# A change to a kernel

A Trainium2 kernel in raw Bass for eight cores. Each change is traced through the code before it is run; then its result is given, and at the end why.

## The inputs

From the reference program:

~~~python
kernel_name = 'mk_macaron_d1_jaxref_1024_885aa4'
def setup_inputs(seed: int = 0):
    np.random.seed(seed)
    _w = jnp.asarray
    def _L0_attn_setup():
        import jax, jax.numpy as jnp
        import numpy as np
        D_MODEL = 1024
        D_STATE = 64
        EPS = 1e-05
        key = jax.random.key(seed)
        ks = jax.random.split(key, 10)
        B, L, M, S = (4, 4096, D_MODEL, D_STATE)
        s = 0.02
        return {'x': jax.random.normal(ks[0], (B, L, M), jnp.float32), 'A_log': jax.random.normal(ks[1], (1, 1, S), jnp.float32), 'Dmat': jax.random.normal(ks[2], (S, M), jnp.float32) * s, 'W_in': jax.random.normal(ks[3], (2 * M, M), jnp.float32) * s, 'b_in': jnp.zeros((2 * M,), jnp.float32), 'W_xp': jax.random.normal(ks[4], (S, M), jnp.float32) * s, 'b_xp': jnp.zeros((S,), jnp.float32), 'W_out': jax.random.normal(ks[5], (M, M), jnp.float32) * s, 'b_out': jnp.zeros((M,), jnp.float32), 'gamma': jnp.ones((M,), jnp.float32), 'beta': jnp.zeros((M,), jnp.float32)}
    _L0_attn_in = _L0_attn_setup()
    def _L0_ffn_setup():
        import jax, jax.numpy as jnp
        import numpy as np
        CAPACITY_FACTOR = 1.0
        def _route(token_inputs, Wg, capacity):
            dt = token_inputs.dtype
            logits = jnp.einsum('bnd,de->bne', token_inputs, Wg)
            gates = jax.nn.softmax(logits, axis=-1)
            expert_idx = jnp.argmax(gates, axis=-1)
            mask = jax.nn.one_hot(expert_idx, Wg.shape[1], dtype=dt)
            gate = jnp.sum(gates * mask, axis=-1)
            pos = jnp.cumsum(mask, axis=1) * mask - mask
            keep = mask * (pos < capacity).astype(dt)
            pos_oh = jax.nn.one_hot(pos.astype(jnp.int32), capacity, dtype=dt)
            dispatch = keep[..., None] * pos_oh
            combine = dispatch * gate[:, :, None, None]
            return (dispatch, combine)
        key = jax.random.key(seed)
        k1, k2, k3, k4 = jax.random.split(key, 4)
        B, N, D, E, H = (8, 2048, 1024, 8, 4096)
        return {'token_inputs': jax.random.normal(k1, (B, N, D), dtype=jnp.float32), 'Wg': jax.random.normal(k2, (D, E), dtype=jnp.float32) * 0.02, 'W1': jax.random.normal(k3, (E, D, H), dtype=jnp.float32) * 0.02, 'W2': jax.random.normal(k4, (E, H, D), dtype=jnp.float32) * 0.02}
    _L0_ffn_in = _L0_ffn_setup()
    _d = {
        "L0_attn_x": _L0_attn_in["x"],
        "L0_attn_A_log": _L0_attn_in["A_log"],
        "L0_attn_Dmat": _L0_attn_in["Dmat"],
        "L0_attn_W_in": _L0_attn_in["W_in"],
        "L0_attn_b_in": _L0_attn_in["b_in"],
        "L0_attn_W_xp": _L0_attn_in["W_xp"],
        "L0_attn_b_xp": _L0_attn_in["b_xp"],
        "L0_attn_W_out": _L0_attn_in["W_out"],
        "L0_attn_b_out": _L0_attn_in["b_out"],
        "L0_attn_gamma": _L0_attn_in["gamma"],
        "L0_attn_beta": _L0_attn_in["beta"],
        "L0_ffn_Wg": _L0_ffn_in["Wg"],
        "L0_ffn_W1": _L0_ffn_in["W1"],
        "L0_ffn_W2": _L0_ffn_in["W2"],
    }
    _x0 = _d["L0_attn_x"]
    _d["L0_attn_x"] = jax.random.normal(jax.random.fold_in(jax.random.key(seed), 1), (1, 16384, 1024), dtype=_x0.dtype)
    del _x0
    return _d
~~~

## The kernel

This version passes the check below. Parts that the changes do not touch are left out, as marked.

~~~python
import numpy as np
from contextlib import ExitStack
import concourse.bass as bass
import concourse.mybir as mybir
from concourse.bass_utils import run_bass_kernel_spmd
from concourse.bass_core_rust import IndirectOffsetOnAxis
F32 = mybir.dt.float32
BF16 = mybir.dt.bfloat16
U32 = mybir.dt.uint32
I32 = mybir.dt.int32
AF = mybir.ActivationFunctionType
ALU = mybir.AluOpType
AX = mybir.AxisListType
N_TOK = 16384
D = 1024
H = 4096
E = 8
CAP = N_TOK // E
NT = N_TOK // 128
NCH = N_TOK // 512
NQ = N_TOK // 512
NCORES = 8
SLICE_OF = (7, 6, 1, 0, 5, 4, 3, 2)
OWN = 28
EPS = 1e-5
# ... lines 26 to 29 left out
MAGIC = float(0x5F3759DF)
NXS = 144
CST = {}
CST_W = 0
# ... lines 34 to 38 left out
def yrow(gq):
    return 128 + (gq % 4) * 4096 + (gq // 4) * 512
def build():
    nc = bass.Bass("TRN2", target_bir_lowering=False, dynamic_dma_scratch_size=8192)
    def din(name, shape, dt=F32):
        return nc.dram_tensor(name, shape, dt, kind="ExternalInput").ap()
    def dram(name, shape, dt):
        return nc.dram_tensor(name, shape, dt).ap()
# ... lines 47 to 62 left out
    out_d = nc.dram_tensor("out", [CAP, D], F32, kind="ExternalOutput").ap()
# ... lines 64 to 71 left out
    with ExitStack() as ctx:
        base = 8448
        KB = 1024
        def at(name, shape, dt, off):
            return nc.alloc_sbuf_tensor_at(name, shape, dt, offset=base + off)
# ... lines 77 to 79 left out
        XGT = [at(f"XGT{i}", [128, 4096], BF16, (160 + 8 * i) * KB) for i in range(2)]
        XG = [at(f"XG{i}", [128, D], F32, (176 + 4 * i) * KB) for i in range(2)]
        XNB = [at(f"XNB{i}", [128, D], BF16, (184 + 2 * i) * KB) for i in range(2)]
        YO = [at(f"YO{i}", [128, D], BF16, (188 + 2 * i) * KB) for i in range(2)]
        XS = at("XS", [128, D], F32, 192 * KB)
        BETB = at("BETB", [128, D], F32, 196 * KB)
        Y1G = [at(f"Y1G{i}", [128, D], BF16, (200 + 2 * i) * KB) for i in range(2)]
        LOG = at("LOG", [128, 1024], F32, 204 * KB)
        pofs = [208 * KB]
        def small(name, w, dt=F32):
            n = w * (2 if dt == BF16 else 4)
            n = (n + 31) // 32 * 32
            t = at(name, [128, w], dt, pofs[0])
            pofs[0] += n
            return t
        CS_ = small("CST", CST_W)
        MX1 = small("MX1", NT)
        KG = small("KG", NT)
        SLOT = small("SLOT", NT, U32)
        SUTB = small("SUTB", 128, BF16)
        ONESB = small("ONESB", 128, BF16)
        IDB = small("IDB", 128, BF16)
        WGCB = small("WGCB", 256, BF16)
        GB = small("GB", 256, BF16)
        IDQ = [small(f"IDQ{i}", 4, U32) for i in range(2)]
        BN = small("BN", 12)
        MV = small("MV", 2)
        CAR = [small(f"CAR{i}", 8) for i in range(2)]
        BINPP = small("BINPP", 16)
        HBIN = small("HBIN", 16)
        AA = small("AA", 1)
        BXPM = small("BXPM", 32)
        BW = small("BW", 8)
        rT = [small(f"rT{i}", 4) for i in range(6)]
        rE = [small(f"rE{i}", 32) for i in range(3)]
        OHB = small("OHB", 32, BF16)
        assert base + pofs[0] <= 229368, base + pofs[0] - 229368
        XT = [at(f"XT{i}", [128, 4096], F32, (64 + 16 * i) * KB) for i in range(4)]
        SQ = at("SQ", [128, 384], F32, 128 * KB)
        WGC32 = at("WGC32", [128, 256], F32, 130 * KB)
        WGT = at("WGT", [128, 64], F32, 131 * KB)
        LGS1 = [at(f"LGS1_{i}", [128, 512], F32, (132 + 2 * i) * KB) for i in range(2)]
        TOKID = at("TOKID", [128, 128], U32, 136 * KB)
        SCI = at("SCI", [128, NT], U32, 137 * KB + 512)
        CSN = at("CSN", [128, 8], F32, 137 * KB)
        MVX = at("MVX", [128, 2 * NT], F32, 200 * KB)
        RSD = at("RSD", [128, NT], F32, 201 * KB)
        rN = [at(f"rN{i}", [128, NT], F32, 201 * KB + 512 * (i + 1)) for i in range(3)]
        WINT = at("WINT", [128, 8 * 2048], BF16, 0)
        WST = [at(f"WST{i}", [128, 2048], F32, (32 + 8 * i) * KB) for i in range(4)]
        WOUTN = at("WOUTN", [128, 8 * 1024], BF16, 32 * KB)
        WOUTT = at("WOUTT", [128, 8 * 1024], BF16, 48 * KB)
        X1 = [at("X1_0", [128, D], F32, 192 * KB), at("X1_1", [128, D], F32, 196 * KB)]
        XP = at("XP", [128, 8 * 512], BF16, 64 * KB)
        ZT = [at(f"ZT{i}", [128, 8 * 512], BF16, (72 + 8 * i) * KB) for i in range(2)]
        YS = at("YS", [128, 8 * 512], BF16, 88 * KB)
        US = [at(f"US{i}", [64, 512], F32, (96 + 2 * i) * KB) for i in range(2)]
        HF = [at(f"HF{i}", [64, 512], F32, (100 + 2 * i) * KB) for i in range(2)]
        HB = at("HB", [64, 512], BF16, 104 * KB)
        WXPT = at("WXPT", [128, 512], BF16, 105 * KB)
        LGS3 = at("LGS3", [128, 512], F32, 106 * KB)
        DMATB = at("DMATB", [64, D], BF16, 108 * KB)
        X1R = [at(f"X1R{i}", [128, D], F32, (110 + 4 * i) * KB) for i in range(2)]
        X2 = [at(f"X2_{i}", [128, D], F32, (118 + 4 * i) * KB) for i in range(2)]
        XN3 = at("XN3", [128, 16 * D], BF16, 128 * KB)
        l4 = 204 * KB
        CSC = at("CSC", [128, NT], F32, l4)
        FW = at("FW", [128, 8], F32, l4 + 512)
        VAR1 = at("VAR1", [128, 4], F32, l4 + 544)
        MUT = at("MUT", [128, 4], F32, l4 + 3968)
        S1 = at("S1", [128, 16], F32, l4 + 576)
        NS2 = at("NS2", [128, 16], F32, l4 + 640)
        RSD3 = at("RSD3", [128, 16], F32, l4 + 704)
        PT2 = at("PT2", [128, 16], F32, l4 + 768)
        KEPT2 = at("KEPT2", [128, 16], F32, l4 + 832)
        MX2 = at("MX2", [128, 16], F32, l4 + 896)
        LOG2 = at("LOG2", [128, 128], F32, l4 + 1024)
        OH2 = at("OH2", [128, 128], F32, l4 + 1536)
        CB = at("CB", [128, 8], F32, l4 + 2048)
# ... lines 159 to 163 left out
        IDXW = at("IDXW", [128, 56], U32, l4 + 3712)
        EXPJ = at("EXPJ", [128, 8], F32, l4 + 3936)
        BOUTB = at("BOUTB", [128, D], F32, 188 * KB)
        H2 = at("H2", [128, 32 * 256], BF16, 128 * KB)
        XR = XNB
# ... lines 169 to 171 left out
        PH = [ctx.enter_context(nc.psum_tensor(f"PH{i}", [128, 512], F32)) for i in range(2)]
        PT = [ctx.enter_context(nc.psum_tensor(f"PT{i}", [128, 512], F32)) for i in range(2)]
        PY = [ctx.enter_context(nc.psum_tensor(f"PY{i}", [128, 1024], F32)) for i in range(2)]
        PU = PY[0][:, 0:512]
        PL = PY[0][:, 512:1024]
        PHD = [PY[1][:, 0:512], PY[1][:, 512:1024]]
        def cst(name):
            a, b = CST[name]
            return CS_[:, a:b]
        def sem(name):
            return ctx.enter_context(nc.semaphore(name))
# ... lines 183 to 200 left out
        s_xn = sem("s_xn")
# ... lines 202 to 230 left out
        s_st1 = sem("s_st1")
# ... lines 232 to 251 left out
        s_xn3 = sem("s_xn3")
# ... lines 253 to 273 left out
        def _(sp):
# ... lines 275 to 282 left out
            sp.dma_start(out=BETB[:], in_=betb_d[:]).then_inc(s_betb, 16)
            sp.wait_ge(s_ids, 16 * NT)
            for g in range(2):
                sp.dma_start(out=IDQ[g][:],
# ... lines 287 to 289 left out
            for g in range(NQ):
                if g + 2 < NQ:
                    sp.wait_ge(s_xn, 4 * (g + 1))
                    sp.dma_start(out=IDQ[g % 2][:],
                                 in_=idt[yrow(g + 2):yrow(g + 2) + 512, :]
                                 .rearrange("(p j) o -> p (j o)", j=4)).then_inc(s_idq[g % 2], 16)
                if g < 24:
                    for _ in range(6):
                        if nxs >= 1:
                            sp.wait_ge(s_xsd, nxs)
                        src = xp_d[nxs * 128:(nxs + 1) * 128, :] if nxs < NT else \
                            win_d[(nxs - NT) * 128:(nxs - NT + 1) * 128, :]
                        sp.dma_start(out=XS[:], in_=src).then_inc(s_xs, 16)
                        nxs += 1
                if g == NQ - 1:
                    for t in range(2):
                        sp.wait_ge(s_xn, NT + t)
                        sp.dma_start(out=XG[t][:], in_=xp_d[t * 128:(t + 1) * 128, :]
                                     ).then_inc(s_x1ld[t], 16)
                    for dc in range(4):
                        sp.wait_ge(s_h, (NQ - 1) * 32 + 4 * (4 + dc + 1))
                        sp.wait_ge(s_c1[4 + dc], 16 * E)
                        sp.dma_start(out=WST[dc][:], in_=wint_d[:, dc * 2048:(dc + 1) * 2048]
# ... lines 313 to 317 left out
                for ps in range(2):
                    n = 2 * g + ps
                    for i in range(2):
                        yq = y1d[yrow(g):yrow(g) + 512, :].rearrange("(p j) d -> j p d", j=4)
                        sp.wait_ge(s_ye[i], n + 1)
                        sp.dma_start(out=yq[2 * ps + i], in_=YO[i][:]).then_inc(s_yst[i], 16)
                    if g == NQ - 1 and ps == 0:
                        for dc in range(4, 8):
# ... lines 326 to 329 left out
            def x_load(i):
                sp.wait_ge(s_x1, i - 1)
                sp.dma_start(out=XG[i % 2][:], in_=xp_d[i * 128:(i + 1) * 128, :]
                             ).then_inc(s_x1ld[i % 2], 16)
            def x1o_store(i):
                o = i - 4 * OWN
                sp.wait_ge(s_x1, i + 1)
                sp.dma_start(out=x1o[o * 128:(o + 1) * 128, :], in_=X1[i % 2][:]
                             ).then_inc(s_x1o[i % 2], 16)
            def x1r_load(o):
                sp.wait_ge(s_x1o[o % 2], 16 * (o // 2 + 1))
                if o >= 2:
                    sp.wait_ge(s_x2, 2 * (o - 2) + 2)
                sp.dma_start(out=X1R[o % 2][:], in_=x1o[o * 128:(o + 1) * 128, :]
                             ).then_inc(s_x1r[o % 2], 16)
            def x2_store(o):
                sp.wait_ge(s_x2, 2 * o + 2)
                sp.dma_start(out=x2o[o * 128:(o + 1) * 128, :], in_=X2[o % 2][:]
                             ).then_inc(s_x2st[o % 2], 16)
# ... lines 349 to 385 left out
            def xr_load(k):
                if k >= 2:
                    sp.wait_ge(s_t5, k - 1)
                sp.dma_start(out=XR[k % 2][:], in_=xg2[k * 128:(k + 1) * 128, :]
                             ).then_inc(s_xr[k % 2], 16)
            def v1_load(j, hb):
                if j == 0:
                    sp.wait_ge(s_p, 16 * NCH)
                    sp.wait_ge(s_yy, 32)
                else:
                    sp.wait_ge(s_h5, (j - 1) * 32 + 4 * (hb + 1))
                sp.dma_start(out=W1[hb][:], in_=w1b[(j * 8 + hb) * 128:(j * 8 + hb + 1) * 128, :]
                             ).then_inc(s_c1[hb], 16)
            def v2_load(j, hb):
                if j == 0:
                    sp.wait_ge(s_xn3, 16)
                    sp.wait_ge(s_rb, NCH)
                    sp.wait_ge(s_x2st[0], 16 * 8)
                    sp.wait_ge(s_x2st[1], 16 * 8)
                elif hb < 7:
                    sp.wait_ge(s_v2f, (j - 1) * 7 + hb + 1)
                else:
                    sp.wait_ge(s_y5, j)
                sp.dma_start(out=W2[hb][:], in_=w2b[(j * 8 + hb) * 128:(j * 8 + hb + 1) * 128, :]
                             ).then_inc(s_c2[hb], 16)
# ... lines 411 to 445 left out
        def _(g):
# ... lines 447 to 453 left out
            g.reg_mov(b_wrow, E * 1024 - 1)
            g.iota(TOKID[:], [[128, NT]], base=0, channel_multiplier=1).then_inc(s_tok, 1)
            g.dma_start(out=y1d[0:128, :], in_=zro_d[:]).then_inc(s_zpad, 16)
            g.dma_start(out=y2d[R2:R2 + 128, :], in_=zro_d[:]).then_inc(s_zpad, 16)
# ... lines 458 to 471 left out
            def gather(k):
                q = k // 4
                g.wait_ge(s_idq[q % 2], 16 * (q // 2 + 1))
                if k >= 2:
                    g.wait_ge(s_xn, k - 1)
                g.indirect_dma_start(out=XG[k % 2][:], out_offset=None, in_=xp_d[:],
                                     in_offset=IndirectOffsetOnAxis(IDQ[q % 2][:, k % 4:k % 4 + 1], 0),
                                     bounds_check=b_pad, oob_is_err=False
                                     ).then_inc(s_xg[k % 2], 16)
# ... lines 481 to 536 left out
            def add_bout(o):
                g.wait_ge(s_x1a, o + 1)
                g.tensor_tensor(X1R[o % 2][:], X1R[o % 2][:], BOUTB[:], ALU.add).then_inc(s_x1s, 1)
# ... lines 540 to 556 left out
            g.wait_ge(s_zx2, 16 * (R2 // 128))
            g.wait_ge(s_xn3, 16)
            for o in range(16):
                g.indirect_dma_start(out=xg2[:],
# ... lines 561 to 592 left out
        def _(t):
# ... lines 594 to 605 left out
            def rank(PX, n_pre):
                for tt in range(n_pre):
                    for u in range(tt + 1):
                        t.matmul(PX[:, tt * 8:tt * 8 + 8], SUTB[:] if u == tt else ONESB[:],
                                 OHB[:, u * 8:u * 8 + 8], start=(u == 0), stop=(u == tt))
                for u in range(4):
                    mm = t.matmul(PX[:, 32:40], ONESB[:], OHB[:, u * 8:u * 8 + 8],
                                  start=(u == 0), stop=(u == 3))
                return mm
# ... lines 615 to 640 left out
            def transpose(k):
                t.wait_ge(s_xn, k + 1)
                if k < NT:
                    pt = PT[k % 2]
                    if k >= 2:
                        t.wait_ge(s_xgt, k - 1)
                    else:
                        t.wait_ge(s_slot, NCH)
                else:
                    pt = PT[0]
                    t.wait_ge(s_xgt, k)
                pb = pt[:].bitcast(BF16)
                for dc in range(8):
                    mm = t.transpose(pb[:, dc * 128:(dc + 1) * 128],
                                     XNB[k % 2][:, dc * 128:(dc + 1) * 128], IDB[:])
                mm.then_inc(s_tp, 1)
            for k in range(4):
                transpose(k)
            for gq in range(NQ):
# ... lines 660 to 675 left out
                for ps in range(2):
# ... lines 677 to 697 left out
                    mm.then_inc(s_y, 1)
            t.wait_ge(s_g, 32 * NQ)
            t.wait_ge(s_win, 8)
            t.wait_ge(s_p3w, 32)
            t.wait_ge(s_ye[0], 64)
            t.wait_ge(s_ye[1], 64)
            def proj(c, ft):
                r = c * 16 + ft
                if r >= 2:
                    t.wait_ge(s_pj, r - 1)
                for dc in range(8):
                    mm = t.matmul(PH[r % 2][:],
                                  WINT[:, dc * 2048 + ft * 128:dc * 2048 + (ft + 1) * 128],
                                  XGT[c % 2][:, dc * 512:(dc + 1) * 512],
                                  start=(dc == 0), stop=(dc == 7))
                mm.then_inc(s_p, 1)
            def umm(c, ft):
                t.wait_ge(s_pj, c * 16 + ft + 1)
                if ft == 0 and c >= 1:
                    t.wait_ge(s_u, c)
                return t.matmul(PU[0:64, :], WXPT[:, ft * 64:(ft + 1) * 64],
                                XP[:, ft * 512:(ft + 1) * 512], start=(ft == 0), stop=(ft == 7))
# ... lines 720 to 733 left out
            for c in range(NCH + 1):
                prev = c - 1
                if c < NCH:
                    t.wait_ge(s_xgt, 4 * (NQ + c + 1))
                for ft in range(8):
                    if c < NCH:
# ... lines 740 to 742 left out
                    if c >= 1:
                        m = prev * 8 + ft
                        if ft == 0:
                            t.wait_ge(s_hb, c)
                            if prev > OWN:
                                t.wait_ge(s_x2, 8 * (prev - OWN))
                        if m >= 2:
                            t.wait_ge(s_ys, m - 1)
# ... lines 751 to 767 left out
                for ft in range(8, 16):
                    if c < NCH:
                        proj(c, ft)
                        if ft == 8:
                            umm(c, 7).then_inc(s_pu, 1)
                        if ft % 2 == 1 and c + 1 < NCH:
                            transpose(4 * (NQ + c + 1) + (ft - 9) // 2)
                        if c == 0 and ft == 10:
                            t.wait_ge(s_won, 16)
                            for mc in range(8):
                                for n in range(8):
                                    mm = t.matmul(PT[1][:, mc * 8:mc * 8 + 8],
                                                  WOUTN[:, n * 1024 + mc * 128:
                                                        n * 1024 + (mc + 1) * 128],
# ... lines 782 to 784 left out
                    if c >= 1:
# ... lines 786 to 796 left out
                        if ft == 15:
                            t.wait_ge(s_oh2, c)
                            rank(PT[1], 4 if prev >= OWN else 0).then_inc(s_px2, 1)
            def transpose5(k):
                t.wait_ge(s_xr[k % 2], 16 * (k // 2 + 1))
                if k >= 2:
                    t.wait_ge(s_xt5, k - 1)
                else:
                    t.wait_ge(s_rb, NCH)
                pb = PT[k % 2][:].bitcast(BF16)
                for dc in range(8):
                    mm = t.transpose(pb[:, dc * 128:(dc + 1) * 128],
                                     XR[k % 2][:, dc * 128:(dc + 1) * 128], IDB[:])
                mm.then_inc(s_t5, 1)
# ... lines 811 to 855 left out
        def _(s):
# ... lines 857 to 860 left out
            for c in range(NCH):
# ... lines 862 to 864 left out
                s.activation(LGS1[c % 2][:], PH[c % 2][:], AF.Copy).then_inc(s_lgs1, 1)
            def xgt_evict(k):
                gq, j = k // 4, k % 4
                s.wait_ge(s_tp, k + 1)
                pb = (PT[k % 2] if k < NT else PT[0])[:].bitcast(BF16)
                s.activation(XGT[gq % 2][:].rearrange("p (c t) -> p c t", t=512)
                             [:, :, j * 128:(j + 1) * 128],
                             pb.rearrange("p (c t) -> p c t", t=128), AF.Copy).then_inc(s_xgt, 1)
# ... lines 873 to 906 left out
            s.wait_ge(s_c2[5], 16 * E)
            def x1s(o):
                s.wait_ge(s_x1r[o % 2], 16 * (o // 2 + 1))
                s.wait_ge(s_st1, OWN + o // 4 + 1)
                s.activation(X1R[o % 2][:], X1R[o % 2][:], AF.Identity, scale=S1[:, o:o + 1],
                             bias=NS2[:, o:o + 1]).then_inc(s_x1a, 1)
            for c in range(NCH + 1):
                prev = c - 1
                ow = 4 * (prev - OWN)
                for ft in range(8):
# ... lines 917 to 926 left out
                for ft in range(8, 16):
                    if c < NCH:
# ... lines 929 to 938 left out
                            s.activation(US[c % 2][:], PU[0:64, :], AF.Identity,
                                         scale=cst("MSK")[0:64, c:c + 1],
                                         bias=BXPM[0:64, c:c + 1]).then_inc(s_u, 1)
                        if ft % 2 == 1 and c + 1 < NCH:
                            xgt_evict(4 * (NQ + c + 1) + (ft - 9) // 2)
                    if c >= 1 and ft == 10:
                        s.wait_ge(s_pl, c)
                        if c >= 2:
# ... lines 947 to 983 left out
        def _(v):
            nd = [0]
            def fin(ins):
                nd[0] += 1
                ins.then_inc(s_dv, 1)
            def fence():
                v.wait_ge(s_dv, nd[0])
            def e3(ap, n=4):
                return ap.rearrange("p (t e) -> p t e", e=8)
            def b_e(ap, n):
                return ap.unsqueeze(2).broadcast_to([128, n, 8])
            def b_t(ap, n):
                return ap.unsqueeze(1).broadcast_to([128, n, 8])
            def rsqrt(out, w, y, a):
                fin(v.tensor_scalar(a.bitcast(I32), w.bitcast(I32), 1, None, ALU.logical_shift_right))
                fence()
                fin(v.tensor_scalar(y.bitcast(I32), a.bitcast(I32), -1.0, MAGIC, ALU.mult, ALU.add))
                for it in range(3):
                    fence()
                    fin(v.tensor_tensor(a, y, y, ALU.mult))
                    fence()
                    fin(v.scalar_tensor_tensor(a, a, -0.5, w, ALU.mult, ALU.mult))
                    fence()
                    fin(v.scalar_tensor_tensor(out if it == 2 else y, a, 1.5, y, ALU.add, ALU.mult))
            v.wait_ge(s_cst, 16)
            v.wait_ge(s_sq, 16)
            fin(v.memset(WGC32[:], 0.0))
# ... lines 1011 to 1031 left out
            v.wait_ge(s_pre, 3)
            v.tensor_copy(BN[:, 0:1], BW[:, 0:1]).then_inc(s_pre, 1)
            ioe = e3(cst("IOE8"))
            def pick(L3, mx, moff):
                v.tensor_reduce(mx, L3, AX.X, ALU.max).then_inc(s_dv, 1)
                nd[0] += 1
                fence()
                fin(v.tensor_tensor(e3(rE[1][:]), L3, b_e(mx, 4), ALU.is_equal))
                fence()
                fin(v.tensor_tensor(e3(rE[1][:]), e3(rE[1][:]), ioe, ALU.mult))
                fence()
                fin(v.tensor_reduce(rT[0][:], e3(rE[1][:]), AX.X, ALU.min))
                fence()
                fin(v.tensor_scalar(rT[0][:], rT[0][:], moff, None, ALU.add))
                fence()
# ... lines 1047 to 1090 left out
            def stats(x):
                fin(v.bn_stats(BN[:, 0:6], x[:, 0:512]))
                fin(v.bn_stats(BN[:, 6:12], x[:, 512:1024]))
                fence()
            def x_tile(k):
                v.wait_ge(s_xg[k % 2], 16 * (k // 2 + 1))
                stats(XG[k % 2])
                fin(v.bn_aggr(MV[:], BN[:]))
                fence()
                fin(v.tensor_scalar(rT[0][:, 0:1], MV[:, 1:2], EPS, None, ALU.add))
                fence()
                rsqrt(rT[3][:, 0:1], rT[0][:, 0:1], rT[1][:, 0:1], rT[2][:, 0:1])
                fence()
                if k >= 2:
                    v.wait_ge(s_tp, k - 1)
                v.tensor_scalar(XNB[k % 2][:], XG[k % 2][:], MV[:, 0:1], rT[3][:, 0:1],
                                ALU.subtract, ALU.mult).then_inc(s_xn, 1)
                v.wait_ge(s_xn, k + 1)
            def c_x1(i):
                v.wait_ge(s_x1ld[i % 2], 16 * (i // 2 + 1))
                v.wait_ge(s_y1g[i % 2], 16 * (i // 2 + 1))
                if i - 2 >= 4 * OWN:
                    v.wait_ge(s_x1o[i % 2], 16 * ((i - 2 - 4 * OWN) // 2 + 1))
                v.scalar_tensor_tensor(X1[i % 2][:], Y1G[i % 2][:], KG[:, i:i + 1], XG[i % 2][:],
                                       ALU.mult, ALU.add).then_inc(s_x1, 1)
            def c_stats(i):
                v.wait_ge(s_x1, i + 1)
                stats(X1[i % 2])
            def c_chain(i):
                j = i % 4
                fin(v.bn_aggr(MV[:], BN[:]))
                fence()
                fin(v.tensor_copy(VAR1[:, j:j + 1], MV[:, 1:2]))
                fin(v.tensor_copy(MUT[:, j:j + 1], MV[:, 0:1]))
                fin(v.tensor_scalar(FW[:, 4 + j:5 + j], MV[:, 1:2], 1.0 + EPS, EPS * EPS,
                                    ALU.mult, ALU.add))
                fence()
                rsqrt(FW[:, j:j + 1], FW[:, 4 + j:5 + j], rT[4][:, 0:1], rT[5][:, 0:1])
                fence()
            def c_norm(i):
                k = NT + i
                v.wait_ge(s_tp, k - 1)
                v.tensor_scalar(XNB[k % 2][:], X1[i % 2][:], MV[:, 0:1], FW[:, i % 4:i % 4 + 1],
                                ALU.subtract, ALU.mult).then_inc(s_xn, 1)
                v.wait_ge(s_xn, k + 1)
            def c_tile(i):
                c_x1(i)
                c_stats(i)
                c_chain(i)
                c_norm(i)
            def c_fin(c):
                fin(v.tensor_scalar(rT[4][:], VAR1[:], EPS, None, ALU.add))
                fence()
                rsqrt(rT[3][:], rT[4][:], rT[5][:], rT[2][:])
                fence()
                fin(v.tensor_tensor(rT[2][:], FW[:, 4:8], FW[:, 0:4], ALU.mult))
                fence()
                last = v.scalar_tensor_tensor(CSC[:, c * 4:c * 4 + 4], rT[3][:], 1.0, rT[2][:],
                                              ALU.add, ALU.mult)
                if c >= OWN:
                    fin(last)
                    o = 4 * (c - OWN)
                    fin(v.tensor_scalar(S1[:, o:o + 4], rT[3][:], 1.0, None, ALU.add))
                    last = v.scalar_tensor_tensor(NS2[:, o:o + 4], MUT[:], -1.0, rT[3][:],
                                                  ALU.mult, ALU.mult)
                last.then_inc(s_st1, 1)
                v.wait_ge(s_st1, c + 1)
                fence()
            for k in range(4):
                x_tile(k)
            nxs = 0
            for gq in range(NQ):
                if gq < 24:
                    for _ in range(6):
                        v.wait_ge(s_xs, 16 * (nxs + 1))
                        if nxs < NT:
                            v.bn_stats(BN[:, 0:6], XS[:, 0:512]).then_inc(s_dv, 1)
                            nd[0] += 1
                            v.bn_stats(BN[:, 6:12], XS[:, 512:1024]).then_inc(s_xsd, 1)
                            fence()
                            v.wait_ge(s_xsd, nxs + 1)
# ... lines 1172 to 1181 left out
                if gq == 24:
# ... lines 1183 to 1191 left out
                    fence()
                    v.tensor_tensor(L8, L8, b_e(RSD[:], NT), ALU.mult).then_inc(s_kgi, 1)
                if gq == 27:
                    v.wait_ge(s_kge, 1)
# ... lines 1196 to 1200 left out
                                           ).then_inc(s_kge, 1)
                    v.wait_ge(s_kge, 2)
                for ps in range(2):
                    for i in range(2):
                        k = 4 * (gq + 1) + 2 * ps + i
                        if k < NT:
                            x_tile(k)
                        else:
                            c_tile(k - NT)
                    n = 2 * gq + ps
                    if gq == NQ - 1:
                        for dc in range(4 * ps, 4 * ps + 4):
                            v.wait_ge(s_wst[dc % 4], 16 * (dc // 4 + 1))
                            if dc == 0:
# ... lines 1215 to 1220 left out
                    if n >= 1:
                        v.wait_ge(s_yst[0], 16 * n)
                    v.tensor_copy(YO[0][:], PY[0][:]).then_inc(s_ye[0], 1)
            c_fin(0)
            v.wait_ge(s_aa, 2)
            v.wait_ge(s_c2[3], 16 * E)
            fin(v.memset(CAR[0][:], 0.0))
            fence()
            def x2_tile(o):
                for sub in range(2):
                    n = 2 * o + sub
                    v.wait_ge(s_yy, n + 1)
                    if sub == 0:
                        v.wait_ge(s_x1s, o + 1)
                        if o >= 2:
                            v.wait_ge(s_x2st[o % 2], 16 * (o // 2))
                        else:
                            v.wait_ge(s_c2[6], 16 * E)
                            v.wait_ge(s_c2[7], 16 * E)
                    v.tensor_tensor(X2[o % 2][:, sub * 512:(sub + 1) * 512], PHD[sub],
                                    X1R[o % 2][:, sub * 512:(sub + 1) * 512], ALU.add
                                    ).then_inc(s_x2, 1)
                v.wait_ge(s_x2, 2 * o + 2)
                stats(X2[o % 2])
                fin(v.bn_aggr(MV[:], BN[:]))
                fence()
                fin(v.tensor_scalar(rT[4][:, 0:1], MV[:, 1:2], EPS, None, ALU.add))
                fence()
                rsqrt(RSD3[:, o:o + 1], rT[4][:, 0:1], rT[5][:, 0:1], rT[2][:, 0:1])
                fence()
                v.tensor_scalar(XN3[:, o * D:(o + 1) * D], X2[o % 2][:], MV[:, 0:1],
                                RSD3[:, o:o + 1], ALU.subtract, ALU.mult).then_inc(s_xn3, 1)
                v.wait_ge(s_xn3, o + 1)
            def route_a(cc):
                own = cc >= OWN
                o = 4 * (cc - OWN)
                v.wait_ge(s_lt, cc + 1)
                pl = PT[1][:, 0:64].rearrange("p (t e) -> p t e", e=16)
                L3 = e3(LOG2[:, o * 8:o * 8 + 32] if own else rE[0][:])
                mx = MX2[:, o:o + 4] if own else rT[1][:]
                fin(v.tensor_tensor(L3, pl[:, :, 0:8], b_e(CSC[:, cc * 4:cc * 4 + 4], 4), ALU.mult))
                fence()
                fin(v.tensor_tensor(L3, L3, pl[:, :, 8:16], ALU.add))
                fence()
                fin(v.tensor_tensor(L3, L3, b_t(BW[:], 4), ALU.add))
                fence()
                pick(L3, mx, cst("MOFF")[:, cc:cc + 1])
                if own:
                    fin(v.tensor_tensor(e3(OH2[:, o * 8:o * 8 + 32]), ioe, b_e(rT[0][:], 4),
                                        ALU.is_equal))
                v.tensor_tensor(e3(OHB[:]), ioe, b_e(rT[0][:], 4), ALU.is_equal).then_inc(s_oh2, 1)
                v.wait_ge(s_oh2, cc + 1)
                fence()
            def route_b(cc):
                own = cc >= OWN
                o = 4 * (cc - OWN)
                v.wait_ge(s_px2, cc + 1)
                if own:
                    if cc == OWN:
                        fin(v.tensor_copy(CB[:], CAR[cc % 2][:]))
                    fin(v.tensor_tensor(e3(rE[2][:]), e3(PT[1][:, 0:32]), b_t(CAR[cc % 2][:], 4),
                                        ALU.add))
                    fence()
                    fin(v.tensor_tensor(rE[2][:], rE[2][:], OH2[:, o * 8:o * 8 + 32], ALU.mult))
                    fence()
                    fin(v.tensor_reduce(PT2[:, o:o + 4], e3(rE[2][:]), AX.X, ALU.add))
                    fence()
                    fin(v.tensor_scalar(KEPT2[:, o:o + 4], PT2[:, o:o + 4], float(CAP), None,
                                        ALU.is_lt))
                v.tensor_tensor(CAR[(cc + 1) % 2][:], CAR[cc % 2][:], PT[1][:, 32:40], ALU.add
                                ).then_inc(s_rb, 1)
                v.wait_ge(s_rb, cc + 1)
                fence()
            for c in range(NCH + 1):
# ... lines 1295 to 1298 left out
                for mc in range(8):
                    if c >= 1:
# ... lines 1301 to 1304 left out
                        if mc == 0 and c >= 2:
                            v.wait_ge(s_pl, c - 1)
                            if prev > OWN:
                                v.wait_ge(s_yy, 8 * (prev - OWN))
                        v.scalar_tensor_tensor(YS[:, mc * 512:(mc + 1) * 512],
                                               ZT[prev % 2][:, mc * 512:(mc + 1) * 512], 1.0,
                                               PHD[m % 2], ALU.add, ALU.mult).then_inc(s_ys, 1)
                    if more:
                        i = nx + mc // 4
                        if mc % 4 == 0:
                            c_x1(i)
                        elif mc % 4 == 1:
                            c_stats(i)
                        elif mc % 4 == 2:
                            c_chain(i)
                        else:
                            c_norm(i)
                if c < NCH:
                    v.wait_ge(s_u, c + 1)
                    init = 0.0 if c == 0 else HF[prev % 2][0:64, 511:512]
                    fin(v.tensor_tensor_scan(HF[c % 2][:], AA[0:64, :].broadcast_to([64, 512]),
                                             US[c % 2][:], init, ALU.mult, ALU.add))
# ... lines 1327 to 1331 left out
                    v.wait_ge(s_pg, 1)
                    v.tensor_copy(GB[:].rearrange("p (c e) -> p c e", e=32)[:, :, 0:8],
                                  e3(PT[1][:, 0:64])).then_inc(s_gb, 1)
                if more:
                    c_tile(nx + 2)
                if own:
                    x2_tile(4 * (prev - OWN))
                if c >= 1:
                    route_a(prev)
                if own:
                    x2_tile(4 * (prev - OWN) + 1)
                if more:
                    c_tile(nx + 3)
                    c_fin(c + 1)
                if own:
                    x2_tile(4 * (prev - OWN) + 2)
                    x2_tile(4 * (prev - OWN) + 3)
                if c >= 1:
                    route_b(prev)
            CF = CAR[NCH % 2]
            fin(v.tensor_scalar(f8[0][:], CB[:], float(CAP), None, ALU.min))
# ... lines 1353 to 1426 left out
def lay_out(inputs):
# ... lines 1428 to 1431 left out
    def chunks(a):
        return np.ascontiguousarray(a.reshape(8, 128, -1).transpose(1, 0, 2).reshape(128, -1))
    cst = np.zeros((128, CST_W), np.float32)
    def put(name, val):
        a, b = CST[name]
        cst[:, a:b] = val
# ... lines 1438 to 1445 left out
    put("IOE8", np.tile(np.arange(8) - 8, 4)[None])
    put("K256", np.tile((np.arange(7) + 1) * 256, 8)[None])
# ... lines 1448 to 1453 left out
    put("ALOG", np.tile(f["L0_attn_A_log"].reshape(64), 2)[:, None])
    put("BXP", np.tile(f["L0_attn_b_xp"].reshape(64), 2)[:, None])
# ... lines 1456 to 1490 left out
def kernel(**inputs):
    nc = build()
    in_maps = lay_out(inputs)
    res = run_bass_kernel_spmd(nc, in_maps, core_ids=list(range(NCORES)))
    out = np.concatenate([np.asarray(res.results[SLICE_OF.index(r)]["out"])
                          for r in range(NCORES)], axis=0)
    return out.reshape(1, N_TOK, D).astype(np.float32)
~~~

## The check

Each version is built for the chip and then run in the instruction-level simulator with its race detector on. The run must end, and the outputs must be finite and agree with the reference within bounds. A version can fail by a data race, a semaphore race, a deadlock, NaN or inf, wrong values, a read of memory that it has not written, or a refusal by the build. The simulator fills memory that was never written with NaN and refuses most reads of bytes that still belong to an earlier tile.

## Change 1, to the kernel above

~~~diff
--- before.py
+++ after.py
@@ -145,8 +145,9 @@
         l4 = 204 * KB
         CSC = at("CSC", [128, NT], F32, l4)
         FW = at("FW", [128, 8], F32, l4 + 512)
-        VAR1 = at("VAR1", [128, 4], F32, l4 + 544)
-        MUT = at("MUT", [128, 4], F32, l4 + 3968)
+        F4 = at("F4", [128, 8], F32, l4 + 544)
+        MVP = at("MVP", [128, 8], F32, l4 + 3968)
+        MVQ = at("MVQ", [128, 4], F32, l4 + 4000)
         S1 = at("S1", [128, 16], F32, l4 + 576)
         NS2 = at("NS2", [128, 16], F32, l4 + 640)
         RSD3 = at("RSD3", [128, 16], F32, l4 + 704)
@@ -770,8 +771,8 @@
                         proj(c, ft)
                         if ft == 8:
                             umm(c, 7).then_inc(s_pu, 1)
-                        if ft % 2 == 1 and c + 1 < NCH:
-                            transpose(4 * (NQ + c + 1) + (ft - 9) // 2)
+                        if ft in (9, 10, 14, 15) and c + 1 < NCH:
+                            transpose(4 * (NQ + c + 1) + (9, 10, 14, 15).index(ft))
                         if c == 0 and ft == 10:
                             t.wait_ge(s_won, 16)
                             for mc in range(8):
@@ -907,7 +908,7 @@
             s.wait_ge(s_c2[5], 16 * E)
             def x1s(o):
                 s.wait_ge(s_x1r[o % 2], 16 * (o // 2 + 1))
-                s.wait_ge(s_st1, OWN + o // 4 + 1)
+                s.wait_ge(s_st1, 2 * OWN + o // 2 + 1)
                 s.activation(X1R[o % 2][:], X1R[o % 2][:], AF.Identity, scale=S1[:, o:o + 1],
                              bias=NS2[:, o:o + 1]).then_inc(s_x1a, 1)
             for c in range(NCH + 1):
@@ -939,8 +940,8 @@
                             s.activation(US[c % 2][:], PU[0:64, :], AF.Identity,
                                          scale=cst("MSK")[0:64, c:c + 1],
                                          bias=BXPM[0:64, c:c + 1]).then_inc(s_u, 1)
-                        if ft % 2 == 1 and c + 1 < NCH:
-                            xgt_evict(4 * (NQ + c + 1) + (ft - 9) // 2)
+                        if ft in (9, 10, 14, 15) and c + 1 < NCH:
+                            xgt_evict(4 * (NQ + c + 1) + (9, 10, 14, 15).index(ft))
                     if c >= 1 and ft == 10:
                         s.wait_ge(s_pl, c)
                         if c >= 2:
@@ -994,17 +995,23 @@
                 return ap.unsqueeze(2).broadcast_to([128, n, 8])
             def b_t(ap, n):
                 return ap.unsqueeze(1).broadcast_to([128, n, 8])
+            def rs_seed(w, y, a):
+                fin(v.tensor_scalar(a.bitcast(I32), w.bitcast(I32), 1, None, ALU.logical_shift_right))
+                fence()
+                fin(v.tensor_scalar(y.bitcast(I32), a.bitcast(I32), -1.0, MAGIC, ALU.mult, ALU.add))
+                fence()
+            def rs_step(out, w, y, a):
+                fin(v.tensor_tensor(a, y, y, ALU.mult))
+                fence()
+                fin(v.scalar_tensor_tensor(a, a, -0.5, w, ALU.mult, ALU.mult))
+                fence()
+                fin(v.scalar_tensor_tensor(out, a, 1.5, y, ALU.add, ALU.mult))
+                fence()
             def rsqrt(out, w, y, a):
-                fin(v.tensor_scalar(a.bitcast(I32), w.bitcast(I32), 1, None, ALU.logical_shift_right))
-                fence()
-                fin(v.tensor_scalar(y.bitcast(I32), a.bitcast(I32), -1.0, MAGIC, ALU.mult, ALU.add))
-                for it in range(3):
-                    fence()
-                    fin(v.tensor_tensor(a, y, y, ALU.mult))
-                    fence()
-                    fin(v.scalar_tensor_tensor(a, a, -0.5, w, ALU.mult, ALU.mult))
-                    fence()
-                    fin(v.scalar_tensor_tensor(out if it == 2 else y, a, 1.5, y, ALU.add, ALU.mult))
+                rs_seed(w, y, a)
+                rs_step(y, w, y, a)
+                rs_step(y, w, y, a)
+                rs_step(out, w, y, a)
             v.wait_ge(s_cst, 16)
             v.wait_ge(s_sq, 16)
             fin(v.memset(WGC32[:], 0.0))
@@ -1116,46 +1123,61 @@
             def c_stats(i):
                 v.wait_ge(s_x1, i + 1)
                 stats(X1[i % 2])
-            def c_chain(i):
+            def ts(ap):
+                return ap.rearrange("p (t s) -> p t s", s=2)
+            def c_aggr(i):
                 j = i % 4
-                fin(v.bn_aggr(MV[:], BN[:]))
-                fence()
-                fin(v.tensor_copy(VAR1[:, j:j + 1], MV[:, 1:2]))
-                fin(v.tensor_copy(MUT[:, j:j + 1], MV[:, 0:1]))
-                fin(v.tensor_scalar(FW[:, 4 + j:5 + j], MV[:, 1:2], 1.0 + EPS, EPS * EPS,
+                fin(v.bn_aggr(MVP[:, 2 * j:2 * j + 2], BN[:]))
+                fence()
+            def c_seed(i):
+                j = 2 * (i % 4)
+                var = ts(MVP[:, j:j + 4])[:, :, 1]
+                fin(v.tensor_scalar(ts(FW[:, j:j + 4])[:, :, 0], var, 1.0 + EPS, EPS * EPS,
                                     ALU.mult, ALU.add))
-                fence()
-                rsqrt(FW[:, j:j + 1], FW[:, 4 + j:5 + j], rT[4][:, 0:1], rT[5][:, 0:1])
+                fin(v.tensor_scalar(ts(FW[:, j:j + 4])[:, :, 1], var, EPS, None, ALU.add))
+                fence()
+                rs_seed(FW[:, j:j + 4], rT[4][:], rT[5][:])
+                rs_step(rT[4][:], FW[:, j:j + 4], rT[4][:], rT[5][:])
+            def c_root(i):
+                j = 2 * (i % 4)
+                rs_step(rT[4][:], FW[:, j:j + 4], rT[4][:], rT[5][:])
+                rs_step(F4[:, j:j + 4], FW[:, j:j + 4], rT[4][:], rT[5][:])
+            def c_scales(i):
+                j = 2 * (i % 4)
+                f1 = ts(F4[:, j:j + 4])[:, :, 0]
+                f2 = ts(F4[:, j:j + 4])[:, :, 1]
+                fin(v.tensor_tensor(rT[2][:, 0:2], ts(FW[:, j:j + 4])[:, :, 0], f1, ALU.mult))
+                fence()
+                last = v.scalar_tensor_tensor(CSC[:, i:i + 2], f2, 1.0, rT[2][:, 0:2],
+                                              ALU.add, ALU.mult)
+                if i >= 4 * OWN:
+                    fin(last)
+                    o = i - 4 * OWN
+                    fin(v.tensor_scalar(S1[:, o:o + 2], f2, 1.0, None, ALU.add))
+                    last = v.scalar_tensor_tensor(NS2[:, o:o + 2], ts(MVP[:, j:j + 4])[:, :, 0],
+                                                  -1.0, f2, ALU.mult, ALU.mult)
+                last.then_inc(s_st1, 1)
+                v.wait_ge(s_st1, i // 2 + 1)
                 fence()
             def c_norm(i):
                 k = NT + i
+                j = 2 * (i % 4)
                 v.wait_ge(s_tp, k - 1)
-                v.tensor_scalar(XNB[k % 2][:], X1[i % 2][:], MV[:, 0:1], FW[:, i % 4:i % 4 + 1],
+                v.tensor_scalar(XNB[k % 2][:], X1[i % 2][:], MVP[:, j:j + 1], F4[:, j:j + 1],
                                 ALU.subtract, ALU.mult).then_inc(s_xn, 1)
                 v.wait_ge(s_xn, k + 1)
-            def c_tile(i):
+            def c_pair(i):
                 c_x1(i)
+                c_x1(i + 1)
                 c_stats(i)
-                c_chain(i)
+                c_aggr(i)
+                c_stats(i + 1)
+                c_aggr(i + 1)
+                c_seed(i)
+                c_root(i)
+                c_scales(i)
                 c_norm(i)
-            def c_fin(c):
-                fin(v.tensor_scalar(rT[4][:], VAR1[:], EPS, None, ALU.add))
-                fence()
-                rsqrt(rT[3][:], rT[4][:], rT[5][:], rT[2][:])
-                fence()
-                fin(v.tensor_tensor(rT[2][:], FW[:, 4:8], FW[:, 0:4], ALU.mult))
-                fence()
-                last = v.scalar_tensor_tensor(CSC[:, c * 4:c * 4 + 4], rT[3][:], 1.0, rT[2][:],
-                                              ALU.add, ALU.mult)
-                if c >= OWN:
-                    fin(last)
-                    o = 4 * (c - OWN)
-                    fin(v.tensor_scalar(S1[:, o:o + 4], rT[3][:], 1.0, None, ALU.add))
-                    last = v.scalar_tensor_tensor(NS2[:, o:o + 4], MUT[:], -1.0, rT[3][:],
-                                                  ALU.mult, ALU.mult)
-                last.then_inc(s_st1, 1)
-                v.wait_ge(s_st1, c + 1)
-                fence()
+                c_norm(i + 1)
             for k in range(4):
                 x_tile(k)
             nxs = 0
@@ -1201,12 +1223,12 @@
                                            ).then_inc(s_kge, 1)
                     v.wait_ge(s_kge, 2)
                 for ps in range(2):
-                    for i in range(2):
-                        k = 4 * (gq + 1) + 2 * ps + i
-                        if k < NT:
-                            x_tile(k)
-                        else:
-                            c_tile(k - NT)
+                    k = 4 * (gq + 1) + 2 * ps
+                    if k < NT:
+                        x_tile(k)
+                        x_tile(k + 1)
+                    else:
+                        c_pair(k - NT)
                     n = 2 * gq + ps
                     if gq == NQ - 1:
                         for dc in range(4 * ps, 4 * ps + 4):
@@ -1221,7 +1243,6 @@
                     if n >= 1:
                         v.wait_ge(s_yst[0], 16 * n)
                     v.tensor_copy(YO[0][:], PY[0][:]).then_inc(s_ye[0], 1)
-            c_fin(0)
             v.wait_ge(s_aa, 2)
             v.wait_ge(s_c2[3], 16 * E)
             fin(v.memset(CAR[0][:], 0.0))
@@ -1242,15 +1263,19 @@
                                     ).then_inc(s_x2, 1)
                 v.wait_ge(s_x2, 2 * o + 2)
                 stats(X2[o % 2])
-                fin(v.bn_aggr(MV[:], BN[:]))
-                fence()
-                fin(v.tensor_scalar(rT[4][:, 0:1], MV[:, 1:2], EPS, None, ALU.add))
-                fence()
-                rsqrt(RSD3[:, o:o + 1], rT[4][:, 0:1], rT[5][:, 0:1], rT[2][:, 0:1])
-                fence()
-                v.tensor_scalar(XN3[:, o * D:(o + 1) * D], X2[o % 2][:], MV[:, 0:1],
-                                RSD3[:, o:o + 1], ALU.subtract, ALU.mult).then_inc(s_xn3, 1)
-                v.wait_ge(s_xn3, o + 1)
+                fin(v.bn_aggr(MVQ[:, 2 * (o % 2):2 * (o % 2) + 2], BN[:]))
+                fence()
+            def x2_pair(o):
+                x2_tile(o)
+                x2_tile(o + 1)
+                fin(v.tensor_scalar(rT[4][:, 0:2], ts(MVQ[:])[:, :, 1], EPS, None, ALU.add))
+                fence()
+                rsqrt(RSD3[:, o:o + 2], rT[4][:, 0:2], rT[5][:, 0:2], rT[2][:, 0:2])
+                for t in range(2):
+                    v.tensor_scalar(XN3[:, (o + t) * D:(o + t + 1) * D], X2[t][:],
+                                    MVQ[:, 2 * t:2 * t + 1], RSD3[:, o + t:o + t + 1],
+                                    ALU.subtract, ALU.mult).then_inc(s_xn3, 1)
+                v.wait_ge(s_xn3, o + 2)
             def route_a(cc):
                 own = cc >= OWN
                 o = 4 * (cc - OWN)
@@ -1310,15 +1335,22 @@
                                                ZT[prev % 2][:, mc * 512:(mc + 1) * 512], 1.0,
                                                PHD[m % 2], ALU.add, ALU.mult).then_inc(s_ys, 1)
                     if more:
-                        i = nx + mc // 4
-                        if mc % 4 == 0:
-                            c_x1(i)
-                        elif mc % 4 == 1:
-                            c_stats(i)
-                        elif mc % 4 == 2:
-                            c_chain(i)
+                        if mc < 2:
+                            c_x1(nx + mc)
+                        elif mc < 4:
+                            c_stats(nx + mc - 2)
+                            c_aggr(nx + mc - 2)
+                        elif mc == 4:
+                            c_seed(nx)
+                        elif mc == 5:
+                            c_root(nx)
+                        elif mc == 6:
+                            c_scales(nx)
+                            c_norm(nx)
                         else:
-                            c_norm(i)
+                            c_norm(nx + 1)
+                if more:
+                    c_pair(nx + 2)
                 if c < NCH:
                     v.wait_ge(s_u, c + 1)
                     init = 0.0 if c == 0 else HF[prev % 2][0:64, 511:512]
@@ -1332,20 +1364,11 @@
                     v.wait_ge(s_pg, 1)
                     v.tensor_copy(GB[:].rearrange("p (c e) -> p c e", e=32)[:, :, 0:8],
                                   e3(PT[1][:, 0:64])).then_inc(s_gb, 1)
-                if more:
-                    c_tile(nx + 2)
-                if own:
-                    x2_tile(4 * (prev - OWN))
                 if c >= 1:
                     route_a(prev)
                 if own:
-                    x2_tile(4 * (prev - OWN) + 1)
-                if more:
-                    c_tile(nx + 3)
-                    c_fin(c + 1)
-                if own:
-                    x2_tile(4 * (prev - OWN) + 2)
-                    x2_tile(4 * (prev - OWN) + 3)
+                    x2_pair(4 * (prev - OWN))
+                    x2_pair(4 * (prev - OWN) + 2)
                 if c >= 1:
                     route_b(prev)
             CF = CAR[NCH % 2]
~~~

### Trace

1. The hunks, in order.
 - SBUF: `VAR1` and `MUT` go; `F4` [128,8] sits at l4+544, `MVP` [128,8] at l4+3968, `MVQ` [128,4] at l4+4000.
 - Tensor queue: phase-3 transposes move from ft 9, 11, 13, 15 to ft 9, 10, 14, 15 (bank `PT[0]`, `s_tp`).
 - Scalar queue: `x1s` waits for `s_st1` at `2 * OWN + o // 2 + 1`; `xgt_evict` moves to the same ft values.
 - Vector: `rsqrt` is split into `rs_seed` and `rs_step`.
 - Vector: `c_chain`, `c_tile` and `c_fin` become `c_aggr`, `c_seed`, `c_root`, `c_scales` and `c_pair`; `s_st1` counts pairs.
 - Vector, phase 2: `c_pair(k - NT)` replaces two `c_tile` calls, and `c_fin(0)` goes.
 - Vector, own tiles: `x2_pair` works through `MVQ`, `RSD3` and `XN3`.
 - Vector, phase 3: the mc schedule changes, `c_pair(nx + 2)` comes before the `s_u` wait, and `route_a` comes before the x2 pairs.
 - The sync and gpsimd queues have no hunk.

2. Space. `F4` takes l4+544 to 576, and `S1` begins at 576. `EXPJ` ends at 3936+32 = 3968. `MVP` takes 3968 to 4000 and `MVQ` 4000 to 4016, below l4+4096, where the small tensors begin at 208 KB. The printed neighbours do not overlap.

3. Is the column arithmetic of the pair right? For i = 0: `c_aggr(0)` writes MVP 0:2 and `c_aggr(1)` writes 2:4. `c_seed` has j = 0, so `ts(MVP[:, 0:4])[:, :, 1]` is columns 1 and 3, the two variances. FW columns 0 and 2 get var·(1+EPS)+EPS², and columns 1 and 3 get var+EPS. After three `rs_step` calls, F4 columns 0 and 2 hold the first factor and 1 and 3 the second. `c_norm(1)` has j = 2 and reads MVP 2 and F4 2. For i = 2, j = 4, and slices 4:8 fit the width of 8. CSC is (f2+1)·(w·f1), equal to the old `c_fin` formula. S1 and NS2 match too. Values are sound.

4. Is `s_st1` still consistent? Tile 112 + o belongs to pair 56 + o//2, whose `c_scales` brings the count to 57 + o//2. The scalar wait is 2·28 + o//2 + 1, the same number. For o = 15 both are 64. Every new read-after-write in the chain has a `fence()` between writer and reader: `rs_seed` and `rs_step` both end with one. The Trainium skill's VectorE page says the pipeline drain alone does not make a same-engine read safe, so these fences are needed, and they are present.

5. `x2_pair`: o is even, so `X2[t]` is tile o+t. `x2_tile(o)` aggregates into MVQ 0:2 and `x2_tile(o+1)` into 2:4. RSD3 o:o+2 is finished and fenced before `XN3` reads it. `s_xn3` rises by two, and the wait is o + 2. The next pair rewrites X2 only after `s_x2st`. This closes.

6. Now the first use of `c_pair`, in phase 2 at gq = 31, ps = 0: k = 4·32 + 0 = 128 = NT, so `c_pair(0)` runs. Its order is `c_x1(i)`, `c_x1(i + 1)`, the stats and chain, then `c_norm(i)`, `c_norm(i + 1)`. The old order was c_x1(0), c_stats(0), c_chain(0), c_norm(0), then c_x1(1). Does anything feeding `c_x1(1)` depend on `c_norm(0)`?

7. `c_x1(1)` begins with `v.wait_ge(s_x1ld[i % 2], 16 * (i // 2 + 1))`, that is `s_x1ld[1]` ≥ 16. The first increment of that semaphore is in the sync block at `g == NQ - 1`: `for t in range(2): sp.wait_ge(s_xn, NT + t)`, then `sp.dma_start(out=XG[t][:], ...)` with `.then_inc(s_x1ld[t], 16)`. For t = 0 the wait is `s_xn` ≥ 128. For t = 1 it is `s_xn` ≥ 129.

8. Who raises `s_xn`? `x_tile(k)` once for each k = 0..127, ending in `v.wait_ge(s_xn, k + 1)`, so the count is exactly 128 after x_tile(127) at gq = 30, ps = 1. The next increment is `c_norm(0)`: k = NT + 0 = 128, closing with `v.wait_ge(s_xn, 129)`. No other printed instruction increments `s_xn`, and those exact equalities leave no room for another.

9. Run both queues by hand. Vector: `s_xn` is 128, and c_x1(0) waits for `s_x1ld[0]` ≥ 16. Sync: the t = 0 wait at 128 passes, XG[0] is loaded and `s_x1ld[0]` becomes 16. Vector passes c_x1(0) once its `Y1G[0]` gather is in (`y1_gather` is partly left out), and `s_x1` becomes 1. Vector then stops in c_x1(1) at `s_x1ld[1]` ≥ 16. Sync stands at `sp.wait_ge(s_xn, 129)`. The only instruction that makes 129 is c_norm(0), which lies behind c_x1(1) on the vector queue. Neither moves.

10. Could another load fill `s_x1ld[1]`? The helper `x_load(i)` increments the same pair, but it first waits for `s_x1` at i − 1. The gq = 31 block loads tiles 0 and 1, so the helper serves later tiles, and its calls would sit behind the stuck wait in the sync stream. It gives no way out. Any hold-up in `Y1G` could only add a further stall.

11. Remaining places, briefly. In phase 3, c_norm(nx+3) needs `s_tp` up to tile nx+1, transposed at ft 10; the move from 11 to 10 puts it earlier, and `xgt_evict` follows the same indices, so `s_tp` and `s_xgt` stay paired. `route_a` now stands ahead of all x2 tiles and waits for `s_lt`; the placement of that producer relative to `own_y` is left out, so it stays undecided. The sync and gpsimd loops of that phase are also left out.

12. Weighing: arithmetic, space, fences and `s_st1` counts hold. The cycle of steps 7 to 9 is on printed lines, is independent of timing, and is met before phase 3 begins. `c_x1(1)` waits for the load of XG[1], that load waits for `s_xn` = 129, and 129 comes only from `c_norm(0)`, queued after `c_x1(1)`. The forecast is a hang at the first `c_pair`.

Verdict before the run: it deadlocks (chance of passing: 3 in 100).

### Result

The version deadlocked.

~~~text
DeadlockException: Deadlock detected!
simulate(): machine quiescent with 5 timeline(s) still parked — deadlock:
  Core 0: SP waits for DVE, DVE waits for SP.
  Core 0: SP is stuck at I-853 (EventSemaphore, just before kernel.py:308): s_xn (Sem123) is 128 and must be >= 129. DVE I-51225 (TensorScalarPtr, kernel.py:1166) would add 1, but comes 46 instructions after I-51179, where DVE is stuck; 127 more instructions would add to it.
  Core 0: DVE is stuck at I-51179 (EventSemaphore, just before kernel.py:1121): s_x1ld1 (Sem182) is 0 and must be >= 16. SP I-854 (DMACopy, kernel.py:308) would add 16, but comes 1 instruction after I-853, where SP is stuck; 63 more instructions would add to it.
  Core 0: PE is stuck at I-23313 (EventSemaphore, just before kernel.py:655): s_xn (Sem123) is 128 and must be >= 129. DVE I-51225 (TensorScalarPtr, kernel.py:1166) would add 1, but comes 46 instructions after I-51179, where DVE is stuck; 127 more instructions would add to it.
  Core 0: PL is stuck at I-2686 (EventSemaphore, just before kernel.py:496): s_x1 (Sem185) is 1 and must be >= 2. DVE I-51181 (TensorScalarPtr, kernel.py:1121) would add 1, but comes 2 instructions after I-51179, where DVE is stuck; 126 more instructions would add to it.
  Core 0: ACT is stuck at I-41603 (EventSemaphore, just before kernel.py:871): s_tp (Sem124) is 128 and must be >= 129. PE I-23322 (Matmult, kernel.py:655) would add 1, but comes 9 instructions after I-23313, where PE is stuck; 127 more instructions would add to it.
~~~

## Trying a fix

Steps 7 to 9 found this cycle: SP needs `s_xn` 129 before loading XG[1], while DVE needs `s_x1ld1` at 16 before `c_norm(0)`. The last old reader of XG[1], `x_tile(127)`, raises `s_xn` to 128, so waiting for NT protects both loads.

~~~diff
--- before.py
+++ after.py
@@ -305,5 +305,5 @@
                 if g == NQ - 1:
                     for t in range(2):
-                        sp.wait_ge(s_xn, NT + t)
+                        sp.wait_ge(s_xn, NT)
                         sp.dma_start(out=XG[t][:], in_=xp_d[t * 128:(t + 1) * 128, :]
                                      ).then_inc(s_x1ld[t], 16)
~~~

Both XG loads can now start at `s_xn` 128, after the last vector read of either buffer, so `c_x1(1)` reaches its data without `c_norm(0)`. The second pair needs `s_x1` values 1 and 2 for its loads. The main risk is a hidden second cycle in phase 3, where `route_a` now precedes every x2 tile and the placement of the `s_lt` producer is left out. Chance of passing: 62 in 100.

The patched version deadlocked.

~~~text
DeadlockException: Deadlock detected!
simulate(): machine quiescent with 5 timeline(s) still parked — deadlock:
  Core 0: DVE waits for PE, PE waits for DVE.
  Core 0: DVE is stuck at I-55920 (EventSemaphore, just before kernel.py:1286): s_lt (Sem202) is 28 and must be >= 29. PE I-31055 (Matmult, kernel.py:794) would add 1, but comes 32 instructions after I-31023, where PE is stuck; 3 more instructions would add to it.
  Core 0: PE is stuck at I-31023 (EventSemaphore, just before kernel.py:730): s_x2 (Sem209) is 0 and must be >= 1. DVE I-55945 (TensorTensor, kernel.py:1261) would add 1, but comes 25 instructions after I-55920, where DVE is stuck; 31 more instructions would add to it.
[cut]
~~~

### A second try, on top of the first

The first fault is gone: DVE is past `c_pair(0)`, and a second cycle that it hid now shows. DVE waits in `route_a(28)` for `s_lt` 29. PE would add it at I-31055, 32 instructions behind I-31023, where PE waits for `s_x2` 1. That count comes from the first half of `x2_tile(0)`, 25 DVE instructions behind the stuck wait. The change moved `route_a(prev)` ahead of the first own tile; the old order was tile 0, `route_a`, tile 1. On the vector queue a repair must run tile 0 first. Moving the whole pair would also make `route_a` wait for later `s_yy` counts, whose order against the rank on PE is left out. Splitting the pair restores the old order: `route_a` touches neither X2 nor MVQ, so the shared rsqrt can follow tile 1. The second pair keeps its order.

~~~diff
--- before.py
+++ after.py
@@ -1267,5 +1267,4 @@
                 fence()
             def x2_pair(o):
-                x2_tile(o)
                 x2_tile(o + 1)
                 fin(v.tensor_scalar(rT[4][:, 0:2], ts(MVQ[:])[:, :, 1], EPS, None, ALU.add))
@@ -1365,8 +1364,11 @@
                     v.tensor_copy(GB[:].rearrange("p (c e) -> p c e", e=32)[:, :, 0:8],
                                   e3(PT[1][:, 0:64])).then_inc(s_gb, 1)
+                if own:
+                    x2_tile(4 * (prev - OWN))
                 if c >= 1:
                     route_a(prev)
                 if own:
                     x2_pair(4 * (prev - OWN))
+                    x2_tile(4 * (prev - OWN) + 2)
                     x2_pair(4 * (prev - OWN) + 2)
                 if c >= 1:
~~~

`x2_tile(0)` raises `s_x2` to 2 before DVE waits for `s_lt`, as in the passing kernel, so PE can go on to its 29th `s_lt` increment. MVQ columns 0:2 stay intact across `route_a`, and each pair still ends at `s_xn3` o + 2. The remaining risk is a left-out wait that conflicts with the transposes at ft 14 and 15 or with the earlier `c_pair`; the run already passed the latter at c = 29. Chance of passing: 82 in 100.

The patched version passed the check.

The last run passes after two failures with different waits, so both mended lines were faults and both cures are real; the split pair was not run without the first edit. The patched version was not run on a chip. It gives up only `route_a` ahead of the first own tile; the joint rsqrt stays. For XG[0] the wait at NT is one count more than its last reader, `x_tile(126)`, requires, as before the change.

## Why change 1 failed

Each queue stops in order at its wait, so a count that its own later instruction starts cannot release it; this follows from the code and both messages. Before the change `c_tile(0)` ran `c_norm(0)` ahead of `c_x1(1)`, which kept SP's one-too-high wait for XG[1] harmless.

The second fault obeys the same rule. Both PE lines are left out, but the message gives their order: PE's wait for `s_x2` 1 at I-31023 stands ahead of I-31055, which would raise `s_lt` to 29. The vector queue must therefore raise that count before `route_a` waits for `s_lt`. The old order did so by running the first own tile ahead of `route_a`; the change put `route_a` first.

A chip would hang too, since both cycles are in the program's own semaphore waits; the Trainium skill's hang page lists unsatisfiable waits as a usual cause (not run on a chip).

The trace in hindsight. The forecast was right, by the right cause; steps 7 to 9 decided it. One reason in step 8 is false: `v.wait_ge` tests for at least, so those waits are not exact equalities and do not rule out another incrementer. The conclusion holds from the first message: `s_xn` stands at 128, and I-51225 and 127 more instructions would add to it, which is the 128 `c_norm` calls. Step 10's claim that `x_load` offers no way out is borne out by SP being parked one instruction before I-854. Step 9's doubt about the `Y1G` gather of tile 0 is settled: `s_x1` reached 1.

Step 11 left the new place of `route_a` undecided on left-out lines. The run of the first try decides it: that order deadlocks by itself at the first own chunk, so the change held two faults. The patched version passed with the value arithmetic of steps 3 and 5 and the `s_st1` counts of step 4 unaltered, which bears them out.

To carry over. When per-tile chains on one engine are paired or reordered, list what each moved wait needs, and check that no other queue gates it on a count that an instruction now queued behind that wait raises. After one such cycle is cured, check the other moved waits too.
